# A change to a kernel

A Trainium2 kernel in raw Bass. Each change is traced through the code before it is run; then its result is given, and at the end why.

## The inputs

From the reference program:

~~~python
kernel_name = 'mk_decoder_preln_d2_seqx_r8_05be36'
~~~

The reference program's inputs, by name, type and shape:

~~~text
x: float32 [16, 64, 256]
ctx_1024: float32 [16, 64, 128]
mask_BxS2_bf1: bool [16, 64]
L0_attn_W_in: float32 [1280, 256]
L0_attn_W_dt: float32 [512, 128]
L0_attn_b_dt: float32 [512]
L0_attn_conv_w: float32 [512, 1, 4]
L0_attn_conv_b: float32 [512]
L0_attn_A_log: float32 [512, 16]
L0_attn_D_param: float32 [512]
L0_attn_W_out: float32 [256, 512]
L0_xattn_Wq: float32 [256, 2048]
L0_xattn_Wk: float32 [128, 2048]
L0_xattn_Wv: float32 [128, 2048]
L0_xattn_Wo: float32 [2048, 256]
L0_xattn_gq: float32 [128]
L0_xattn_gk: float32 [128]
L0_ffn_w_router: float32 [2, 256]
L0_ffn_w_fc: float32 [2, 1024, 256]
L0_ffn_w_proj: float32 [2, 256, 1024]
L1_attn_Wqkv: float32 [768, 256]
L1_attn_b_qkv: float32 [768]
L1_attn_Wout: float32 [256, 256]
L1_attn_b_out: float32 [256]
L1_xattn_Wq: float32 [256, 2048]
L1_xattn_Wk: float32 [128, 1024]
L1_xattn_Wv: float32 [128, 1024]
L1_xattn_Wo: float32 [2048, 256]
L1_ffn_w_gate: float32 [1024, 256]
L1_ffn_w_up: float32 [1024, 256]
L1_ffn_w_down: float32 [256, 1024]
~~~

## The kernel

This version passes the check below. Parts that the changes do not touch are left out, as marked.

~~~python
from contextlib import ExitStack
import concourse.bass as bass
from concourse import mybir
F32 = mybir.dt.float32
BF16 = mybir.dt.bfloat16
U8 = mybir.dt.uint8
ALU = mybir.AluOpType
ACT = mybir.ActivationFunctionType
AX = mybir.AxisListType
B, S, D = 16, 64, 256
TOK = B * S
NT = TOK // 128
KH = D // 128
HALF = TOK // 2
EPS = 1e-5
DI, DXB, DST, DCONV, DTR = 512, 64, 16, 4, 128
NK = DI // 128
CD, HD, NH = 128, 128, 16
NKV = 8
HID = 1024
HB = HID // 128
HDS = D // NH
M_X, M_B, M_C, M_DT = DI, 2 * DI, 2 * DI + DXB, 3 * DI + DXB
M_COLS = M_DT + DTR
MAGIC = 1.5 * 2.0 ** 23
NEG = -1e30
QSCALE = float(HD) ** -0.5
LOG1P_SPLIT = 2.0 ** -8
class Counted:
    def __init__(self, sem):
        self.sem, self.n = sem, 0
# ... lines 32 to 41 left out
def program(nc, io, out):
    ctx = ExitStack()
    with ctx:
        def sb(name, shape, dt=F32):
            return ctx.enter_context(nc.sbuf_tensor(name, shape, dt))
        sems = {}
        def sem(name):
            if name not in sems:
                sems[name] = ctx.enter_context(nc.semaphore(name))
            return sems[name]
        ident = sb("ident", [128, 128])
        identb = sb("identb", [128, 128], BF16)
        ones = sb("ones", [128, 128])
        sel_b = sb("sel_b", [96, 32, 128], BF16)
        sel_c = sb("sel_c", [96, 4, 128], BF16)
# ... lines 57 to 66 left out
        a_log = sb("a_log", [128, NK, DST])
        mpar = sb("mpar", [128, NK, 8])
        qkb = sb("qkb", [128, 4])
        ps = ctx.enter_context(nc.psum_tensor("ps", [128, 8, 512], F32))
        region = {"A": sb("region_a", [128, 48 * 256]), "B": sb("region_b", [128, 48 * 256]),
                  "C": sb("region_c", [128, 64 * 256])}
        def view(name, kb, shape, dt=F32, rows=128):
            size = 4 if dt == F32 else 2 if dt == BF16 else 1
            n = 1
            for d in shape:
                n *= d
            a = int(kb * 256)
            words = n * size // 4
            v = region[name][0:rows, a:a + words]
            if dt != F32:
                v = v.bitcast(dt)
            if len(shape) == 2:
                v = v.rearrange("p (a b) -> p a b", b=shape[1])
            if len(shape) == 3:
                v = v.rearrange("p (a b c) -> p a b c", b=shape[1], c=shape[2])
            return v
        eps_col = small[:, 0:1]
        one_col = small[:, 1:2]
        gq_col, gk_col, g_col = small[:, 3:4], small[:, 4:5], small[:, 5:6]
        m_win = view("B", 0, [KH, M_COLS])
        m_wdt = view("B", 14, [DI])
        m_wout = view("B", 16, [NK, D])
        m_sb = view("B", 20, [2, TOK], BF16, 96)
        m_sc = view("B", 24, [4, TOK], BF16, 96)
        m_part = [view("B", 32 + 2 * i, [TOK], BF16) for i in range(3)]
        m_rest = view("B", 38, [TOK])
        m_dtl = view("B", 42, [TOK])
        m_da = [view("C", 4 * i, [B, S]) for i in range(2)]
        m_dbu = [view("C", 8 + 4 * i, [TOK]) for i in range(2)]
        m_h = [view("C", 16 + 4 * i, [TOK]) for i in range(2)]
        m_hc = [view("C", 24 + 4 * i, [TOK]) for i in range(2)]
        m_u = view("C", 32, [TOK])
        m_delta = view("C", 36, [B, S])
        m_du = view("C", 40, [TOK])
        m_zs = view("C", 44, [TOK])
        m_yg = view("C", 48, [NK, TOK])
        wq = view("A", 0, [KH, NH * HD])
        wk = view("A", 16, [NH * HD])
        wvT = view("A", 24, [NH, CD])
# ... lines 111 to 162 left out
        t_r = view("C", 40, [HID])
        def tiles2(a):
            return ps[:, a, :].rearrange("p (t n) -> p t n", t=2)
        def pair(a):
            return ps[:, a:a + 2, :].rearrange("p a n -> p (a n)")
        def spread(col8):
            return col8.unsqueeze(2).to_broadcast([128, NT, S])
        def head_order(layer):
            order = [(("wvo", i, 0), "dve") for i in range(NH // 2)]
            if layer == 1:
                order += [(("wqk", i, 0), "act") for i in range(NH // 2)]
            for i in range(NH // 2 + 1):
                if i < NH // 2:
                    for a in range(2):
                        order += [(("q", 2 * i + a, c), "act") for c in range(2)]
                        if layer == 0:
                            order += [(("k", 2 * i + a, c), "act") for c in range(2)]
                            order += [(("ss", 2 * i + a, c), "act") for c in range(2)]
                            order += [(("qn", 2 * i + a, 0), "act")]
                if i >= 1:
                    order += [(("pT", i - 1, a), "dve") for a in range(2)]
                    order += [(("o", i - 1, n), "act") for n in range(4)]
            return order
        TURNS = [work_turns(head_order(0)), work_turns(head_order(1))]
        block = ctx.enter_context(nc.Block())
        @block.sync
        def _(sp):
            def load(dst, src, name):
                sp.dma_start(dst, src).then_inc(sem(name), 16)
            for g in range(4):
                load(x[:, 2 * g:2 * g + 2, :], io["x"][:, 2 * g:2 * g + 2, :], f"ld_rows{g}")
# ... lines 194 to 201 left out
            load(m_wout, io["m_wout"], "ld_m")
            load(wvT, io["x0_wvT"], "ld_x0")
            load(wo, io["x0_wo"], "ld_x0")
            load(wq, io["x0_wq"], "ld_x0")
            load(wk, io["x0_wk"], "ld_x0")
            load(ctxT[:, :], io["ctxT"], "ld_x0")
            load(ctxn[:, :, :], io["ctxn"], "ld_x0")
            for k in range(-1, NK):
                sp.wait_ge(sem("m_parts"), k + 2)
                if k < 0:
                    for part in range(3):
                        for a in range(2):
                            load(m_sb[32 * part:32 * part + 32, a, :], m_part[part][32 * a:32 * a + 32, :], "ld_sb")
                    sp.wait_ge(sem("ld_sb"), 96)
                else:
                    if k > 0:
                        sp.wait_ge(sem("m_c"), DST * k)
                    for part in range(3):
                        for a in range(4):
                            load(m_sc[32 * part:32 * part + 32, a, :], m_part[part][32 * a:32 * a + 32, :], "ld_sc")
            sp.wait_ge(sem("ln_xn"), 2 * NT)
            for name, dst in (("f_router", f_router), ("f_fc", f_fc), ("f_proj", f_proj)):
                load(dst, io[name], "ld_f")
            load(a_wqkv, io["a_wqkv"], "ld_a")
            load(a_wout, io["a_wout"], "ld_a")
            sp.wait_ge(sem("ln_xn"), 3 * NT)
            load(a_bias, io["a_bias"], "ld_a")
            load(a_bv, io["a_bv"].partition_broadcast(128), "ld_a")
            load(a_bo, io["a_bo"].partition_broadcast(128), "ld_a")
            for name, dst in (("x1_wvT", wvT1), ("x1_wo", wo1), ("x1_wqT", wqT1), ("x1_wkT", wkT1)):
                load(dst, io[name], "ld_x1")
            sp.wait_ge(sem("ln_xn"), 4 * NT)
            for i, name in enumerate(("t_gate", "t_up", "t_down")):
                load(t_w[i], io[name], "ld_t")
            sp.wait_ge(sem("ln_xn"), 5 * NT)
            load(mask_u8, io["mask"].partition_broadcast(128), "ld_x1m")
            for t in range(NT):
                sp.wait_ge(sem("y_done"), t + 1)
                sp.dma_start(out[:, t, :], x[:, t, :]).then_inc(sem("st_out"), 16)
            sp.wait_ge(sem("st_out"), 16 * NT)
        @block.gpsimd
        def _(pool):
# ... lines 244 to 251 left out
            for i in range(3):
# ... lines 253 to 255 left out
                pool.wait_ge(step.sem, step.n)
                pool.tensor_scalar(t_wq[i], t_w[i], MAGIC, None, ALU.subtract).then_inc(sem("t_wq"), 1)
        @block.scalar
        def _(act):
            step = Counted(sem("act_step"))
            def after(ins):
                step.on(ins)
                act.wait_ge(step.sem, step.n)
            def norm_rows(ln, transposed=True):
                for g in range(4):
                    act.wait_ge(sem("ln_var"), 4 * ln + g + 1)
                    r = rstd[:, 2 * g:2 * g + 2]
                    after(act.activation(r, mv[:, 2 * g:2 * g + 2, 1], ACT.Ln, bias=eps_col))
                    act.activation(r, r, ACT.Exp, scale=-0.5).then_inc(sem("ln_rstd"), 1)
                if transposed:
                    for g in range(4):
                        act.wait_ge(sem("ln_tr"), 4 * ln + g + 1)
                        act.activation(xnT[:, :, 256 * g:256 * g + 256], tiles2(g), ACT.Copy)\
                            .then_inc(sem("ln_T"), 1)
            def exp_tables():
                act.preload_act_table_set("natural_log_exp_and_others")
            exp_tables()
            act.wait_ge(sem("ready"), 1)
            norm_rows(0)
            act.wait_ge(sem("ld_const"), 160)
            act.activation(a_log[:, :, :], a_log[:, :, :], ACT.Exp).then_inc(sem("m_aexp"), 1)
            def split(bank, rows):
                p0, p1 = m_part[0][0:rows], m_part[1][0:rows]
                act.activation(p0, pair(bank)[0:rows], ACT.Copy).then_inc(sem("m_p0"), 1)
            for k in range(NK):
                base = 6 + 4 * (k - 1) if k else 0
                if k == 0:
                    act.wait_ge(sem("m_proj"), 1)
                    act.activation(m_dtl, pair(0), ACT.Copy).then_inc(sem("m_dtl"), 1)
                    act.wait_ge(sem("m_proj"), 2)
                    split(2, 64)
                    act.wait_ge(sem("m_r1"), 1)
                    act.activation(m_part[1][0:64], m_rest[0:64], ACT.Copy).then_inc(sem("m_p1"), 1)
                    base = 2
                    act.wait_ge(sem("ld_sb"), 96)
                else:
                    act.wait_ge(sem("ld_sc"), 192 * k)
                act.wait_ge(sem("m_proj"), base + 1)
                split(4, 128)
                act.wait_ge(sem("m_r1"), k + 2)
                act.activation(m_part[1], m_rest, ACT.Copy).then_inc(sem("m_p1"), 1)
                act.wait_ge(sem("m_proj"), base + 3)
                act.activation(m_zs, pair(2), ACT.Silu).then_inc(sem("m_zs"), 1)
                act.wait_ge(sem("m_conv"), k + 1)
                act.activation(m_u, m_h[0], ACT.Silu, bias=mpar[:, k, 4:5]).then_inc(sem("m_u"), 1)
                exp_tables()
                act.wait_ge(sem("m_proj"), base + 4)
                act.wait_ge(sem("m_b2"), 1)
                act.activation(m_dbu[0], pair(4), ACT.Identity, bias=mpar[:, k, 7:8]).then_inc(sem("m_dtx"), 1)
                after(act.activation(m_dbu[1], pair(4), ACT.Abs, bias=mpar[:, k, 7:8]))
                after(act.activation(m_hc[0], m_dbu[1], ACT.Exp, scale=-1.0))
                act.activation(m_hc[1], m_hc[0], ACT.Ln, bias=one_col).then_inc(sem("m_ln"), 1)
                act.wait_ge(sem("m_delta"), k + 1)
                for n in range(DST):
                    u = DST * k + n
                    if u >= 2:
                        act.wait_ge(sem("m_scan"), u - 1)
                    act.activation(m_da[n % 2][:, :, 1:S], m_delta[:, :, 1:S], ACT.Exp,
                                   scale=a_log[:, k, n:n + 1]).then_inc(sem("m_da"), 1)
            def cross(layer):
                turns, tag = TURNS[layer], f"x{layer}"
                filled, freed = sem(tag + "_filled"), sem(tag + "_free_act")
                def bank(job):
                    w = turns[job][0]
                    act.wait_ge(filled, w + 1)
                    return ps[:, 6 + w % 2, :]
                if layer == 1:
                    for i in range(NH // 2):
                        b = bank(("wqk", i, 0))
                        act.activation(wqk[:, 2 * i:2 * i + 2].rearrange("p a b c -> p (a b c)"), b,
                                       ACT.Copy).then_inc(freed, 1)
                def exps(i):
                    act.wait_ge(sem(tag + "_shift"), i + 1)
                    act.activation(sm_e, sm_t, ACT.Exp).then_inc(sem(tag + "_exp"), 1)
                def queries(h):
                    for c in range(2):
                        b = bank(("q", h, c))
                        if layer == 0:
                            act.activation(q_sq[:, c * HALF:c * HALF + HALF], b, ACT.Square)
                            a = h % 2 * TOK + c * HALF
                            act.activation(q_T[:, a:a + HALF], b, ACT.Copy).then_inc(freed, 1)
                        else:
                            dst = q_T.rearrange("p (b a q) -> p b a q", a=2, q=S)[:, 8 * c:8 * c + 8, h % 2, :]
                            act.activation(dst, b.rearrange("p (b q) -> p b q", q=S), ACT.Copy).then_inc(freed, 1)
                def keys(h):
                    if h >= 1:
# ... lines 347 to 421 left out
            for t in range(NT + 1):
# ... lines 423 to 429 left out
                if t >= 1:
                    act.wait_ge(sem("t_htr"), t)
                    act.activation(t_hqT, ps[:, 4, :].bitcast(BF16).rearrange("p (k n) -> p k n", k=HB),
                                   ACT.Copy).then_inc(sem("t_hT"), 1)
        @block.tensor
        def _(pe):
            def norm_rows(ln):
                for g in range(4):
                    pe.wait_ge(sem("ln_xn"), 8 * ln + 2 * g + 2)
                    for k in range(KH):
                        for a in range(2):
                            last = pe.transpose(tiles2(g)[:, k, 128 * a:128 * a + 128],
                                                xn[:, 2 * g + a, 128 * k:128 * k + 128], ident[:, :])
                    last.then_inc(sem("ln_tr"), 1)
                pe.wait_ge(sem("ln_T"), 4 * ln + 4)
            pe.wait_ge(sem("ld_const"), 160)
            norm_rows(0)
            pe.wait_ge(sem("ld_m"), 64)
            def project(bank, lhs, rows=128, rhs=None, halves=KH):
                for c in range(2):
                    for k in range(halves):
                        last = pe.matmul(ps[0:rows, bank + c, :], lhs(k),
                                         (rhs if rhs is not None else xnT[:, k, :])[:, c * HALF:c * HALF + HALF],
                                         start=(k == 0), stop=(k == halves - 1))
                last.then_inc(sem("m_proj"), 1)
            for kk in range(NK):
                if kk == 0:
                    project(0, lambda k: m_win[:, k, M_DT:M_COLS])
                    project(2, lambda k: m_win[:, k, M_B:M_C], 64)
                else:
                    pe.wait_ge(sem("m_scan"), DST * kk)
                    pe.wait_ge(sem("m_hc"), DST * kk)
                project(4, lambda k: m_win[:, k, M_C + 128 * kk:M_C + 128 * kk + 128])
                if kk == 0:
                    pe.wait_ge(sem("m_dtl"), 1)
                project(0, lambda k: m_win[:, k, M_X + 128 * kk:M_X + 128 * kk + 128])
                pe.wait_ge(sem("m_r1"), 1)
                project(2, lambda k: m_win[:, k, 128 * kk:128 * kk + 128])
                pe.wait_ge(sem("m_r1"), kk + 2)
                project(4, lambda k: m_wdt[:, 128 * kk:128 * kk + 128], 128, m_dtl, 1)
                pe.wait_ge(sem("ld_sb"), 96)
                pe.wait_ge(sem("ld_sc"), 192 * (kk + 1))
                def put_b(n):
                    u = DST * kk + n
                    if n >= 2:
                        pe.wait_ge(sem("m_dbu"), u - 1)
                    r = u % 32
                    for c in range(2):
                        last = pe.matmul(ps[:, 2 * (n % 2) + c, :], sel_b[:, r, :],
                                         m_sb[:, u // 32, c * HALF:c * HALF + HALF], start=True, stop=True)
                    last.then_inc(sem("m_b"), 1)
                pe.wait_ge(sem("m_conv"), kk + 1)
                pe.wait_ge(sem("m_zs"), kk + 1)
                put_b(0)
                pe.wait_ge(sem("m_ln"), kk + 1)
                for n in range(DST + 1):
                    u = DST * kk + n
                    if n + 1 < DST:
                        put_b(n + 1)
                    if n < DST:
                        if n >= 1:
                            pe.wait_ge(sem("m_hc"), u)
                        for c in range(2):
                            last = pe.matmul(ps[:, 4 + c, :], sel_c[:, n % 4, :],
                                             m_sc[:, n // 4, c * HALF:c * HALF + HALF], start=True, stop=True)
                        last.then_inc(sem("m_c"), 1)
                    if n >= 1:
                        pe.wait_ge(sem("m_hc"), u)
                        if n == 1 and kk >= 1:
                            pe.wait_ge(sem("m_yd"), kk)
                        for c in range(2):
                            last = pe.matmul(ps[:, 6 + c, :], ident[:, :],
                                             m_hc[(n - 1) % 2][:, c * HALF:c * HALF + HALF],
                                             start=(n == 1), stop=(n == DST))
                        last.then_inc(sem("m_y"), 1)
            pe.wait_ge(sem("m_yg"), NK)
            for t in range(NT):
                for k in range(NK):
                    last = pe.matmul(tiles2(t // 2)[:, t % 2, :], m_yg[:, k, 128 * t:128 * t + 128], m_wout[:, k, :],
                                     start=(k == 0), stop=(k == NK - 1))
                last.then_inc(sem("m_out"), 1)
            def cross(layer):
                turns, tag = TURNS[layer], f"x{layer}"
                by_turn = {w: (by, n) for w, by, n in turns.values()}
                pe.wait_ge(sem("ld_" + tag), 96 if layer == 0 else 64)
                def bank(job):
                    w = turns[job][0]
                    if w >= 2:
# ... lines 518 to 772 left out
        def _(dve):
            step = Counted(sem("dve_step"))
            def after(ins):
                step.on(ins)
                dve.wait_ge(step.sem, step.n)
            def norm_rows(ln, ready=None):
                def scale(g):
                    dve.wait_ge(sem("ln_rstd"), 4 * ln + g + 1)
                    for t in (2 * g, 2 * g + 1):
                        dve.tensor_scalar(xn[:, t, :], x[:, t, :], mv[:, t, 0:1], rstd[:, t:t + 1],
                                          ALU.subtract, ALU.mult).then_inc(sem("ln_xn"), 1)
                for g in range(4):
                    if ln == 0:
                        dve.wait_ge(sem(f"ld_rows{g}"), 16)
                    if ready is not None:
                        dve.wait_ge(ready[0], ready[1][g])
                        after(dve.tensor_tensor(x[:, 2 * g:2 * g + 2, :], tiles2(g), x[:, 2 * g:2 * g + 2, :],
                                                ALU.add))
                    for t in (2 * g, 2 * g + 1):
                        last = dve.bn_stats(stats[:, t, :], x[:, t, :])
                    after(last)
                    for t in (2 * g, 2 * g + 1):
                        last = dve.bn_aggr(mv[:, t, :], stats[:, t, :])
                    last.then_inc(sem("ln_var"), 1)
                    if g >= 1:
                        scale(g - 1)
                scale(3)
            dve.memset(eps_col, EPS)
            dve.memset(one_col, 1.0).then_inc(sem("ready"), 1)
            norm_rows(0)
            for i in range(2):
                after(dve.memset(m_da[i][:, :, 0:1], 0.0))
            dve.wait_ge(sem("ld_const"), 160)
            dve.tensor_scalar(mpar[:, :, 7:8], mpar[:, :, 6:7], 2.0, None, ALU.mult).then_inc(sem("m_b2"), 1)
            dve.wait_ge(sem("m_aexp"), 1)
            after(dve.tensor_scalar(a_log[:, :, :], a_log[:, :, :], -1.0, None, ALU.mult))
            def split(bank, rows, count):
                rest = m_rest[0:rows]
                dve.wait_ge(sem("m_p0"), count)
                dve.tensor_tensor(rest, pair(bank)[0:rows], m_part[0][0:rows], ALU.subtract)\
                    .then_inc(sem("m_r1"), 1)
                dve.wait_ge(sem("m_p1"), count)
                dve.tensor_tensor(m_part[2][0:rows], rest, m_part[1][0:rows], ALU.subtract)\
                    .then_inc(sem("m_parts"), 1)
            for k in range(NK):
                base = 2 if k == 0 else 6 + 4 * (k - 1)
                if k == 0:
                    split(2, 64, 1)
                    dve.wait_ge(sem("ld_sb"), 96)
                else:
                    dve.wait_ge(sem("ld_sc"), 192 * k)
                split(4, 128, k + 2)
                dve.wait_ge(sem("m_proj"), base + 2)
                raw = pair(0).rearrange("p (b t) -> p b t", t=S)
                acc = m_h[0].rearrange("p (b t) -> p b t", t=S)
                after(dve.tensor_scalar(m_h[0], pair(0), mpar[:, k, DCONV - 1:DCONV], None, ALU.mult))
                for lag in range(1, DCONV):
                    ins = dve.scalar_tensor_tensor(out=acc[:, :, lag:], in0=raw[:, :, :S - lag],
                                                   scalar=mpar[:, k, DCONV - 1 - lag:DCONV - lag],
                                                   in1=acc[:, :, lag:], op0=ALU.mult, op1=ALU.add)
                    if lag < DCONV - 1:
                        after(ins)
                ins.then_inc(sem("m_conv"), 1)
                dve.wait_ge(sem("m_ln"), k + 1)
                e, ln1 = m_hc[0], m_hc[1]
                after(dve.tensor_scalar(m_h[1], e, 1.0 / 3.0, -0.5, ALU.mult, ALU.add))
                after(dve.tensor_tensor(m_h[1], m_h[1], e, ALU.mult))
                after(dve.scalar_tensor_tensor(out=m_h[1], in0=m_h[1], scalar=1.0, in1=e, op0=ALU.add, op1=ALU.mult))
                dve.wait_ge(sem("m_u"), k + 1)
                after(dve.tensor_scalar(m_dbu[1], e, LOG1P_SPLIT, None, ALU.is_lt))
                after(dve.copy_predicated(ln1, m_dbu[1].bitcast(mybir.dt.uint32), m_h[1]))
                after(dve.scalar_tensor_tensor(out=m_delta.rearrange("p b t -> p (b t)"), in0=m_dbu[0], scalar=0.0,
                                               in1=ln1, op0=ALU.max, op1=ALU.add))
                dve.tensor_tensor(m_du, m_delta.rearrange("p b t -> p (b t)"), m_u, ALU.mult)\
                    .then_inc(sem("m_delta"), 1)
                dve.wait_ge(sem("m_delta"), k + 1)
                for n in range(DST):
                    u = DST * k + n
                    dve.wait_ge(sem("m_b"), u + 1)
                    dve.tensor_tensor(m_dbu[n % 2], pair(2 * (n % 2)), m_du, ALU.mult).then_inc(sem("m_dbu"), 1)
                    dve.wait_ge(sem("m_dbu"), u + 1)
                    dve.wait_ge(sem("m_da"), u + 1)
                    dve.tensor_tensor_scan(m_h[n % 2], m_da[n % 2].rearrange("p b t -> p (b t)"), m_dbu[n % 2], 0.0,
                                           ALU.mult, ALU.add).then_inc(sem("m_scan"), 1)
                    dve.wait_ge(sem("m_scan"), u + 1)
                    dve.wait_ge(sem("m_c"), u + 1)
                    if u >= 2:
                        dve.wait_ge(sem("m_y"), u - 1)
                    dve.tensor_tensor(m_hc[n % 2], pair(4), m_h[n % 2], ALU.mult).then_inc(sem("m_hc"), 1)
                dve.wait_ge(sem("m_y"), DST * (k + 1))
                dve.scalar_tensor_tensor(out=m_yg[:, k, :], in0=m_u, scalar=mpar[:, k, 5:6], in1=pair(6),
                                         op0=ALU.mult, op1=ALU.add).then_inc(sem("m_yd"), 1)
                dve.wait_ge(sem("m_yd"), k + 1)
                dve.wait_ge(sem("m_zs"), k + 1)
                dve.tensor_tensor(m_yg[:, k, :], m_yg[:, k, :], m_zs, ALU.mult).then_inc(sem("m_yg"), 1)
            def cross(layer):
                turns, tag = TURNS[layer], f"x{layer}"
                filled, freed = sem(tag + "_filled"), sem(tag + "_free_dve")
                def bank(job):
                    w = turns[job][0]
                    dve.wait_ge(filled, w + 1)
                    return ps[:, 6 + w % 2, :]
                for i in range(NH // 2):
                    b = bank(("wvo", i, 0))
                    dve.tensor_copy(wvo[:, 2 * i:2 * i + 2, :], b.rearrange("p (a n) -> p a n", a=2)).then_inc(freed, 1)
                top, den = small[:, 128:144], small[:, 144:160]
                def over_keys(col16):
                    return col16.unsqueeze(2).to_broadcast([128, B, S])
                def shift(i):
                    s = pair(4).rearrange("p (a b) -> p a b", b=S)
                    dve.wait_ge(sem(tag + "_s"), i + 1)
                    if layer == 0:
                        dve.wait_ge(sem("x0_rq"), 2 * i + 2)
                        ins = dve.tensor_tensor(sm_t, s, over_keys(small[:, 112:128]), ALU.mult)
                    else:
                        ins = dve.scalar_tensor_tensor(out=sm_t, in0=s, scalar=QSCALE, in1=mask_add,
                                                       op0=ALU.mult, op1=ALU.add)
                    ins.then_inc(sem(tag + "_t"), 1)
                    dve.wait_ge(sem(tag + "_t"), i + 1)
                    after(dve.tensor_reduce(top, sm_t, AX.X, ALU.max))
                    dve.tensor_tensor(sm_t, sm_t, over_keys(top), ALU.subtract).then_inc(sem(tag + "_shift"), 1)
                def divide(i):
                    dve.wait_ge(sem(tag + "_exp"), i + 1)
                    if layer == 1:
                        after(dve.tensor_tensor(sm_e, sm_e, mask_f, ALU.mult))
                    after(dve.tensor_reduce(den, sm_e, AX.X, ALU.add))
                    if layer == 1:
                        after(dve.tensor_scalar(den, den, 1e-30, None, ALU.max))
                    after(dve.reciprocal(den, den))
                    dve.tensor_tensor(sm_t, sm_e, over_keys(den), ALU.mult).then_inc(sem(tag + "_p"), 1)
                for i in range(NH // 2 + 1):
                    if i >= 1:
                        shift(i - 1)
                        divide(i - 1)
                    if i < NH // 2 and layer == 0:
                        for a in range(2):
                            for c in range(2):
                                cs = slice(c * HALF, c * HALF + HALF)
                                dve.wait_ge(sem("x0_rk"), 2 * (2 * i + a) + c + 1)
                                dve.tensor_tensor(k_T[a][:, cs], k_gain[:, cs], k_rn[:, cs], ALU.mult)\
                                    .then_inc(sem("x0_kT"), 1)
                    if i >= 1:
                        for a in range(2):
                            dve.tensor_copy(p_T[:, a, :], bank(("pT", i - 1, a))).then_inc(freed, 1)
# ... lines 917 to 1048 left out
    def kparts(a):
        return a.reshape(-1, 128, a.shape[1]).transpose(1, 0, 2)
# ... lines 1051 to 1061 left out
    mpar = np.concatenate([i["L0_attn_conv_w"].reshape(DI, DCONV), i["L0_attn_conv_b"][:, None],
                           i["L0_attn_D_param"][:, None], i["L0_attn_b_dt"][:, None], zero], axis=1)
# ... lines 1064 to 1066 left out
    sel_b = np.repeat((row == np.arange(32)[None, :])[:, :, None], 128, axis=2)
    sel_c = row[:, :, None] == 4 * (np.arange(128)[None, None, :] // 16) + np.arange(4)[None, :, None]
# ... lines 1069 to 1100 left out
def kernel(**inputs):
# ... lines 1102 to 1105 left out
    arrays, io = {}, {}
    for name, a in layouts({k: np.asarray(v) for k, v in inputs.items()}).items():
        arrays[f"in_{name}"] = a
        io[name] = nc.dram_tensor(f"in_{name}", a.shape, mybir.dt.from_np(a.dtype), kind="ExternalInput").ap()
    out = nc.dram_tensor("out_x", (128, NT, D), F32, kind="ExternalOutput").ap()
# ... lines 1111 to 1114 left out
~~~

## The check

Each version is built for the chip and then run in the instruction-level simulator with its race detector on. The run must end, and the outputs must be finite and agree with the reference within bounds. A version can fail by a data race, a semaphore race, a deadlock, NaN or inf, wrong values, a read of memory that it has not written, or a refusal by the build. The simulator fills memory that was never written with NaN and refuses most reads of bytes that still belong to an earlier tile.

## Change 1, to the kernel above

~~~diff
--- before.py
+++ after.py
@@ -92,19 +92,17 @@
         m_wdt = view("B", 14, [DI])
         m_wout = view("B", 16, [NK, D])
         m_sb = view("B", 20, [2, TOK], BF16, 96)
-        m_sc = view("B", 24, [4, TOK], BF16, 96)
-        m_part = [view("B", 32 + 2 * i, [TOK], BF16) for i in range(3)]
-        m_rest = view("B", 38, [TOK])
-        m_dtl = view("B", 42, [TOK])
+        m_sc = [view("B", 24 + 8 * i, [4, TOK], BF16, 96) for i in range(2)]
+        m_part = [view("B", 40 + 2 * i, [TOK], BF16) for i in range(3)]
+        m_rest, m_dtl, m_e, m_ln, m_dtx, m_acc = [view("A", 4 * i, [TOK]) for i in range(6)]
         m_da = [view("C", 4 * i, [B, S]) for i in range(2)]
         m_dbu = [view("C", 8 + 4 * i, [TOK]) for i in range(2)]
         m_h = [view("C", 16 + 4 * i, [TOK]) for i in range(2)]
         m_hc = [view("C", 24 + 4 * i, [TOK]) for i in range(2)]
-        m_u = view("C", 32, [TOK])
-        m_delta = view("C", 36, [B, S])
-        m_du = view("C", 40, [TOK])
-        m_zs = view("C", 44, [TOK])
-        m_yg = view("C", 48, [NK, TOK])
+        m_u = view("C", 32, [NK, TOK])
+        m_delta = [view("C", 48 + 4 * i, [B, S]) for i in range(2)]
+        m_du = view("C", 56, [TOK])
+        m_zs = view("C", 60, [TOK])
         wq = view("A", 0, [KH, NH * HD])
         wk = view("A", 16, [NH * HD])
         wvT = view("A", 24, [NH, CD])
@@ -167,6 +165,19 @@
             return ps[:, a:a + 2, :].rearrange("p a n -> p (a n)")
         def spread(col8):
             return col8.unsqueeze(2).to_broadcast([128, NT, S])
+        def proj_no(what, k):
+            if what == "low rank":
+                return 1
+            if what == "B":
+                return 2
+            if k == 0 and what != "z":
+                return {"u": 3, "C": 4, "dt": 5}[what]
+            if what == "z":
+                return 9 + 4 * k if k < NK - 1 else 6 + 4 * k
+            return 5 + 4 * (k - 1) + {"dt": 1, "u": 2, "C": 3}[what]
+        PROJ_PAIR = {"u": 4, "C": 6, "dt": 0}
+        def proj_pair(what, k):
+            return PROJ_PAIR[what] if k == 0 and what != "z" else 6
         def head_order(layer):
             order = [(("wvo", i, 0), "dve") for i in range(NH // 2)]
             if layer == 1:
@@ -202,8 +213,6 @@
             load(m_wout, io["m_wout"], "ld_m")
             load(wvT, io["x0_wvT"], "ld_x0")
             load(wo, io["x0_wo"], "ld_x0")
-            load(wq, io["x0_wq"], "ld_x0")
-            load(wk, io["x0_wk"], "ld_x0")
             load(ctxT[:, :], io["ctxT"], "ld_x0")
             load(ctxn[:, :, :], io["ctxn"], "ld_x0")
             for k in range(-1, NK):
@@ -214,11 +223,15 @@
                             load(m_sb[32 * part:32 * part + 32, a, :], m_part[part][32 * a:32 * a + 32, :], "ld_sb")
                     sp.wait_ge(sem("ld_sb"), 96)
                 else:
-                    if k > 0:
-                        sp.wait_ge(sem("m_c"), DST * k)
+                    if k >= 2:
+                        sp.wait_ge(sem("m_hc"), DST * (k - 1))
                     for part in range(3):
                         for a in range(4):
-                            load(m_sc[32 * part:32 * part + 32, a, :], m_part[part][32 * a:32 * a + 32, :], "ld_sc")
+                            load(m_sc[k % 2][32 * part:32 * part + 32, a, :], m_part[part][32 * a:32 * a + 32, :], "ld_sc")
+            sp.wait_ge(sem("m_delta"), NK)
+            sp.wait_ge(sem("m_u"), NK)
+            load(wq, io["x0_wq"], "ld_x0")
+            load(wk, io["x0_wk"], "ld_x0")
             sp.wait_ge(sem("ln_xn"), 2 * NT)
             for name, dst in (("f_router", f_router), ("f_fc", f_fc), ("f_proj", f_proj)):
                 load(dst, io[name], "ld_f")
@@ -279,44 +292,70 @@
             norm_rows(0)
             act.wait_ge(sem("ld_const"), 160)
             act.activation(a_log[:, :, :], a_log[:, :, :], ACT.Exp).then_inc(sem("m_aexp"), 1)
-            def split(bank, rows):
-                p0, p1 = m_part[0][0:rows], m_part[1][0:rows]
-                act.activation(p0, pair(bank)[0:rows], ACT.Copy).then_inc(sem("m_p0"), 1)
-            for k in range(NK):
-                base = 6 + 4 * (k - 1) if k else 0
+            def done(what, k):
+                act.wait_ge(sem("m_proj"), proj_no(what, k))
+                return pair(proj_pair(what, k))
+            def part0(src, rows, count):
+                if count == 1:
+                    act.wait_ge(sem("ld_sb"), 96)
+                if count >= 2:
+                    act.wait_ge(sem("ld_sc"), 192 * (count - 1))
+                act.activation(m_part[0][0:rows], src[0:rows], ACT.Copy).then_inc(sem("m_p0"), 1)
+            def part1(rows, count):
+                act.wait_ge(sem("m_r1"), count + 1)
+                act.activation(m_part[1][0:rows], m_rest[0:rows], ACT.Copy).then_inc(sem("m_p1"), 1)
+            def step_in(k):
+                src = done("dt", k)
                 if k == 0:
-                    act.wait_ge(sem("m_proj"), 1)
-                    act.activation(m_dtl, pair(0), ACT.Copy).then_inc(sem("m_dtl"), 1)
-                    act.wait_ge(sem("m_proj"), 2)
-                    split(2, 64)
-                    act.wait_ge(sem("m_r1"), 1)
-                    act.activation(m_part[1][0:64], m_rest[0:64], ACT.Copy).then_inc(sem("m_p1"), 1)
-                    base = 2
-                    act.wait_ge(sem("ld_sb"), 96)
+                    act.wait_ge(sem("m_b2"), 1)
                 else:
-                    act.wait_ge(sem("ld_sc"), 192 * k)
-                act.wait_ge(sem("m_proj"), base + 1)
-                split(4, 128)
-                act.wait_ge(sem("m_r1"), k + 2)
-                act.activation(m_part[1], m_rest, ACT.Copy).then_inc(sem("m_p1"), 1)
-                act.wait_ge(sem("m_proj"), base + 3)
-                act.activation(m_zs, pair(2), ACT.Silu).then_inc(sem("m_zs"), 1)
+                    act.wait_ge(sem("m_delta"), k)
+                act.activation(m_dtx, src, ACT.Identity, bias=mpar[:, k, 7:8])
+                act.activation(m_e, src, ACT.Abs, bias=mpar[:, k, 7:8]).then_inc(sem("m_ax"), 1)
+            def step_log(k):
+                act.wait_ge(sem("m_ax"), k + 1)
+                after(act.activation(m_e, m_e, ACT.Exp, scale=-1.0))
+                act.activation(m_ln, m_e, ACT.Ln, bias=one_col).then_inc(sem("m_ln"), 1)
+            def channels(k):
                 act.wait_ge(sem("m_conv"), k + 1)
-                act.activation(m_u, m_h[0], ACT.Silu, bias=mpar[:, k, 4:5]).then_inc(sem("m_u"), 1)
-                exp_tables()
-                act.wait_ge(sem("m_proj"), base + 4)
-                act.wait_ge(sem("m_b2"), 1)
-                act.activation(m_dbu[0], pair(4), ACT.Identity, bias=mpar[:, k, 7:8]).then_inc(sem("m_dtx"), 1)
-                after(act.activation(m_dbu[1], pair(4), ACT.Abs, bias=mpar[:, k, 7:8]))
-                after(act.activation(m_hc[0], m_dbu[1], ACT.Exp, scale=-1.0))
-                act.activation(m_hc[1], m_hc[0], ACT.Ln, bias=one_col).then_inc(sem("m_ln"), 1)
-                act.wait_ge(sem("m_delta"), k + 1)
-                for n in range(DST):
-                    u = DST * k + n
-                    if u >= 2:
-                        act.wait_ge(sem("m_scan"), u - 1)
-                    act.activation(m_da[n % 2][:, :, 1:S], m_delta[:, :, 1:S], ACT.Exp,
-                                   scale=a_log[:, k, n:n + 1]).then_inc(sem("m_da"), 1)
+                act.activation(m_u[:, k, :], m_acc, ACT.Silu, bias=mpar[:, k, 4:5]).then_inc(sem("m_u"), 1)
+            act.wait_ge(sem("m_proj"), 1)
+            act.activation(m_dtl, pair(0), ACT.Copy).then_inc(sem("m_dtl"), 1)
+            act.wait_ge(sem("m_proj"), 2)
+            part0(pair(2), 64, 0)
+            part1(64, 0)
+            part0(done("C", 0), 128, 1)
+            part1(128, 1)
+            step_in(0)
+            step_log(0)
+            channels(0)
+            exp_tables()
+            for u in range(NK * DST):
+                k, n = u // DST, u % DST
+                if n == 0:
+                    act.wait_ge(sem("m_delta"), k + 1)
+                if u >= 2:
+                    act.wait_ge(sem("m_scan"), u - 1)
+                act.activation(m_da[n % 2][:, :, 1:S], m_delta[k % 2][:, :, 1:S], ACT.Exp,
+                               scale=a_log[:, k, n:n + 1]).then_inc(sem("m_da"), 1)
+                if k < NK - 1:
+                    if n == 2:
+                        step_in(k + 1)
+                    if n == 3:
+                        step_log(k + 1)
+                    if n == 10:
+                        part0(done("C", k + 1), 128, k + 2)
+                    if n == 12:
+                        part1(128, k + 2)
+                    if n == DST - 1:
+                        channels(k + 1)
+                if n == DST - 1:
+                    z = done("z", k)
+                    act.wait_ge(sem("m_yg"), k)
+                    if k < NK - 1:
+                        act.wait_ge(sem("m_delta"), k + 2)
+                    act.activation(m_zs, z, ACT.Silu).then_inc(sem("m_zs"), 1)
+                    exp_tables()
             def cross(layer):
                 turns, tag = TURNS[layer], f"x{layer}"
                 filled, freed = sem(tag + "_filled"), sem(tag + "_free_act")
@@ -445,67 +484,90 @@
             pe.wait_ge(sem("ld_const"), 160)
             norm_rows(0)
             pe.wait_ge(sem("ld_m"), 64)
-            def project(bank, lhs, rows=128, rhs=None, halves=KH):
-                for c in range(2):
+            def project(pair_at, lhs, rows=128, rhs=None, halves=KH, cs=(0, 1)):
+                for c in cs:
                     for k in range(halves):
-                        last = pe.matmul(ps[0:rows, bank + c, :], lhs(k),
+                        last = pe.matmul(ps[0:rows, pair_at + c, :], lhs(k),
                                          (rhs if rhs is not None else xnT[:, k, :])[:, c * HALF:c * HALF + HALF],
                                          start=(k == 0), stop=(k == halves - 1))
-                last.then_inc(sem("m_proj"), 1)
-            for kk in range(NK):
-                if kk == 0:
-                    project(0, lambda k: m_win[:, k, M_DT:M_COLS])
-                    project(2, lambda k: m_win[:, k, M_B:M_C], 64)
+                if cs[-1] == 1:
+                    last.then_inc(sem("m_proj"), 1)
+            def steps(k):
+                project(proj_pair("dt", k), lambda _: m_wdt[:, 128 * k:128 * k + 128], 128, m_dtl, 1)
+            def columns(what, k, cs=(0, 1)):
+                a = {"u": M_X, "C": M_C, "z": 0}[what] + 128 * k
+                project(proj_pair(what, k), lambda kh: m_win[:, kh, a:a + 128], cs=cs)
+            project(0, lambda k: m_win[:, k, M_DT:M_COLS])
+            project(2, lambda k: m_win[:, k, M_B:M_C], 64)
+            columns("u", 0)
+            columns("C", 0)
+            pe.wait_ge(sem("m_dtl"), 1)
+            steps(0)
+            def put_b(u):
+                if u == 0:
+                    pe.wait_ge(sem("m_ax"), 1)
+                    pe.wait_ge(sem("ld_sb"), 96)
                 else:
-                    pe.wait_ge(sem("m_scan"), DST * kk)
-                    pe.wait_ge(sem("m_hc"), DST * kk)
-                project(4, lambda k: m_win[:, k, M_C + 128 * kk:M_C + 128 * kk + 128])
-                if kk == 0:
-                    pe.wait_ge(sem("m_dtl"), 1)
-                project(0, lambda k: m_win[:, k, M_X + 128 * kk:M_X + 128 * kk + 128])
-                pe.wait_ge(sem("m_r1"), 1)
-                project(2, lambda k: m_win[:, k, 128 * kk:128 * kk + 128])
-                pe.wait_ge(sem("m_r1"), kk + 2)
-                project(4, lambda k: m_wdt[:, 128 * kk:128 * kk + 128], 128, m_dtl, 1)
-                pe.wait_ge(sem("ld_sb"), 96)
-                pe.wait_ge(sem("ld_sc"), 192 * (kk + 1))
-                def put_b(n):
-                    u = DST * kk + n
-                    if n >= 2:
-                        pe.wait_ge(sem("m_dbu"), u - 1)
-                    r = u % 32
-                    for c in range(2):
-                        last = pe.matmul(ps[:, 2 * (n % 2) + c, :], sel_b[:, r, :],
-                                         m_sb[:, u // 32, c * HALF:c * HALF + HALF], start=True, stop=True)
-                    last.then_inc(sem("m_b"), 1)
-                pe.wait_ge(sem("m_conv"), kk + 1)
-                pe.wait_ge(sem("m_zs"), kk + 1)
-                put_b(0)
-                pe.wait_ge(sem("m_ln"), kk + 1)
-                for n in range(DST + 1):
-                    u = DST * kk + n
-                    if n + 1 < DST:
-                        put_b(n + 1)
-                    if n < DST:
-                        if n >= 1:
-                            pe.wait_ge(sem("m_hc"), u)
-                        for c in range(2):
-                            last = pe.matmul(ps[:, 4 + c, :], sel_c[:, n % 4, :],
-                                             m_sc[:, n // 4, c * HALF:c * HALF + HALF], start=True, stop=True)
-                        last.then_inc(sem("m_c"), 1)
-                    if n >= 1:
-                        pe.wait_ge(sem("m_hc"), u)
-                        if n == 1 and kk >= 1:
-                            pe.wait_ge(sem("m_yd"), kk)
-                        for c in range(2):
-                            last = pe.matmul(ps[:, 6 + c, :], ident[:, :],
-                                             m_hc[(n - 1) % 2][:, c * HALF:c * HALF + HALF],
-                                             start=(n == 1), stop=(n == DST))
-                        last.then_inc(sem("m_y"), 1)
+                    pe.wait_ge(sem("m_dbu"), u)
+                for c in range(2):
+                    last = pe.matmul(ps[:, c, :], sel_b[:, u % 32, :], m_sb[:, u // 32, c * HALF:c * HALF + HALF],
+                                     start=True, stop=True)
+                last.then_inc(sem("m_b"), 1)
+            def put_c(u):
+                k, n = u // DST, u % DST
+                if u == 0:
+                    pe.wait_ge(sem("m_r1"), 1)
+                else:
+                    pe.wait_ge(sem("m_hc"), u)
+                if n == 0:
+                    pe.wait_ge(sem("ld_sc"), 192 * (k + 1))
+                for c in range(2):
+                    last = pe.matmul(ps[:, 2 + c, :], sel_c[:, n % 4, :],
+                                     m_sc[k % 2][:, n // 4, c * HALF:c * HALF + HALF], start=True, stop=True)
+                last.then_inc(sem("m_c"), 1)
+            def add_state(u):
+                k, n = u // DST, u % DST
+                pe.wait_ge(sem("m_hc"), u + 1)
+                if u == 0:
+                    pe.wait_ge(sem("m_conv"), 1)
+                elif n == 0:
+                    pe.wait_ge(sem("m_yd"), k)
+                for c in range(2):
+                    last = pe.matmul(ps[:, 4 + c, :], ident[:, :], m_hc[n % 2][:, c * HALF:c * HALF + HALF],
+                                     start=(n == 0), stop=(n == DST - 1))
+                last.then_inc(sem("m_y"), 1)
+            put_b(0)
+            for u in range(NK * DST):
+                k, n = u // DST, u % DST
+                put_c(u)
+                if u >= 1:
+                    add_state(u - 1)
+                if u + 1 < NK * DST:
+                    put_b(u + 1)
+                if k < NK - 1:
+                    if n == 1:
+                        if k == 0:
+                            pe.wait_ge(sem("m_r1"), 2)
+                        else:
+                            pe.wait_ge(sem("m_zs"), k)
+                        steps(k + 1)
+                    if n in (3, 4):
+                        pe.wait_ge(sem("m_ax"), k + 2)
+                        columns("u", k + 1, (n - 3,))
+                    if n in (7, 9):
+                        pe.wait_ge(sem("m_conv"), k + 2)
+                        columns("C", k + 1, ((n - 7) // 2,))
+                if n in (12, 14):
+                    if k < NK - 1:
+                        pe.wait_ge(sem("m_r1"), k + 3)
+                    else:
+                        pe.wait_ge(sem("m_zs"), k)
+                    columns("z", k, ((n - 12) // 2,))
+            add_state(NK * DST - 1)
             pe.wait_ge(sem("m_yg"), NK)
             for t in range(NT):
                 for k in range(NK):
-                    last = pe.matmul(tiles2(t // 2)[:, t % 2, :], m_yg[:, k, 128 * t:128 * t + 128], m_wout[:, k, :],
+                    last = pe.matmul(tiles2(t // 2)[:, t % 2, :], m_u[:, k, 128 * t:128 * t + 128], m_wout[:, k, :],
                                      start=(k == 0), stop=(k == NK - 1))
                 last.then_inc(sem("m_out"), 1)
             def cross(layer):
@@ -806,26 +868,25 @@
             dve.tensor_scalar(mpar[:, :, 7:8], mpar[:, :, 6:7], 2.0, None, ALU.mult).then_inc(sem("m_b2"), 1)
             dve.wait_ge(sem("m_aexp"), 1)
             after(dve.tensor_scalar(a_log[:, :, :], a_log[:, :, :], -1.0, None, ALU.mult))
-            def split(bank, rows, count):
-                rest = m_rest[0:rows]
-                dve.wait_ge(sem("m_p0"), count)
-                dve.tensor_tensor(rest, pair(bank)[0:rows], m_part[0][0:rows], ALU.subtract)\
+            def done(what, k):
+                dve.wait_ge(sem("m_proj"), proj_no(what, k))
+                return pair(proj_pair(what, k))
+            def rest_of(src, rows, count):
+                dve.wait_ge(sem("m_p0"), count + 1)
+                dve.tensor_tensor(m_rest[0:rows], src[0:rows], m_part[0][0:rows], ALU.subtract)\
                     .then_inc(sem("m_r1"), 1)
-                dve.wait_ge(sem("m_p1"), count)
-                dve.tensor_tensor(m_part[2][0:rows], rest, m_part[1][0:rows], ALU.subtract)\
+            def last_part(rows, count):
+                dve.wait_ge(sem("m_r1"), count + 1)
+                dve.wait_ge(sem("m_p1"), count + 1)
+                dve.tensor_tensor(m_part[2][0:rows], m_rest[0:rows], m_part[1][0:rows], ALU.subtract)\
                     .then_inc(sem("m_parts"), 1)
-            for k in range(NK):
-                base = 2 if k == 0 else 6 + 4 * (k - 1)
-                if k == 0:
-                    split(2, 64, 1)
-                    dve.wait_ge(sem("ld_sb"), 96)
-                else:
-                    dve.wait_ge(sem("ld_sc"), 192 * k)
-                split(4, 128, k + 2)
-                dve.wait_ge(sem("m_proj"), base + 2)
-                raw = pair(0).rearrange("p (b t) -> p b t", t=S)
-                acc = m_h[0].rearrange("p (b t) -> p b t", t=S)
-                after(dve.tensor_scalar(m_h[0], pair(0), mpar[:, k, DCONV - 1:DCONV], None, ALU.mult))
+            def convolve(k):
+                src = done("u", k)
+                raw = src.rearrange("p (b t) -> p b t", t=S)
+                acc = m_acc.rearrange("p (b t) -> p b t", t=S)
+                if k:
+                    dve.wait_ge(sem("m_u"), k)
+                after(dve.tensor_scalar(m_acc, src, mpar[:, k, DCONV - 1:DCONV], None, ALU.mult))
                 for lag in range(1, DCONV):
                     ins = dve.scalar_tensor_tensor(out=acc[:, :, lag:], in0=raw[:, :, :S - lag],
                                                    scalar=mpar[:, k, DCONV - 1 - lag:DCONV - lag],
@@ -833,38 +894,62 @@
                     if lag < DCONV - 1:
                         after(ins)
                 ins.then_inc(sem("m_conv"), 1)
+            def softplus(k):
                 dve.wait_ge(sem("m_ln"), k + 1)
-                e, ln1 = m_hc[0], m_hc[1]
-                after(dve.tensor_scalar(m_h[1], e, 1.0 / 3.0, -0.5, ALU.mult, ALU.add))
-                after(dve.tensor_tensor(m_h[1], m_h[1], e, ALU.mult))
-                after(dve.scalar_tensor_tensor(out=m_h[1], in0=m_h[1], scalar=1.0, in1=e, op0=ALU.add, op1=ALU.mult))
-                dve.wait_ge(sem("m_u"), k + 1)
-                after(dve.tensor_scalar(m_dbu[1], e, LOG1P_SPLIT, None, ALU.is_lt))
-                after(dve.copy_predicated(ln1, m_dbu[1].bitcast(mybir.dt.uint32), m_h[1]))
-                after(dve.scalar_tensor_tensor(out=m_delta.rearrange("p b t -> p (b t)"), in0=m_dbu[0], scalar=0.0,
-                                               in1=ln1, op0=ALU.max, op1=ALU.add))
-                dve.tensor_tensor(m_du, m_delta.rearrange("p b t -> p (b t)"), m_u, ALU.mult)\
-                    .then_inc(sem("m_delta"), 1)
-                dve.wait_ge(sem("m_delta"), k + 1)
-                for n in range(DST):
-                    u = DST * k + n
-                    dve.wait_ge(sem("m_b"), u + 1)
-                    dve.tensor_tensor(m_dbu[n % 2], pair(2 * (n % 2)), m_du, ALU.mult).then_inc(sem("m_dbu"), 1)
-                    dve.wait_ge(sem("m_dbu"), u + 1)
-                    dve.wait_ge(sem("m_da"), u + 1)
-                    dve.tensor_tensor_scan(m_h[n % 2], m_da[n % 2].rearrange("p b t -> p (b t)"), m_dbu[n % 2], 0.0,
-                                           ALU.mult, ALU.add).then_inc(sem("m_scan"), 1)
-                    dve.wait_ge(sem("m_scan"), u + 1)
-                    dve.wait_ge(sem("m_c"), u + 1)
-                    if u >= 2:
-                        dve.wait_ge(sem("m_y"), u - 1)
-                    dve.tensor_tensor(m_hc[n % 2], pair(4), m_h[n % 2], ALU.mult).then_inc(sem("m_hc"), 1)
+                poly, below = m_zs, m_rest
+                after(dve.tensor_scalar(poly, m_e, 1.0 / 3.0, -0.5, ALU.mult, ALU.add))
+                after(dve.tensor_tensor(poly, poly, m_e, ALU.mult))
+                after(dve.scalar_tensor_tensor(out=poly, in0=poly, scalar=1.0, in1=m_e, op0=ALU.add, op1=ALU.mult))
+                dve.wait_ge(sem("m_p1"), k + 1)
+                after(dve.tensor_scalar(below, m_e, LOG1P_SPLIT, None, ALU.is_lt))
+                after(dve.copy_predicated(m_ln, below.bitcast(mybir.dt.uint32), poly))
+                if k >= 2:
+                    dve.wait_ge(sem("m_da"), DST * (k - 1))
+                dve.scalar_tensor_tensor(out=m_delta[k % 2].rearrange("p b t -> p (b t)"), in0=m_dtx, scalar=0.0,
+                                         in1=m_ln, op0=ALU.max, op1=ALU.add).then_inc(sem("m_delta"), 1)
+            def finish_block(k):
                 dve.wait_ge(sem("m_y"), DST * (k + 1))
-                dve.scalar_tensor_tensor(out=m_yg[:, k, :], in0=m_u, scalar=mpar[:, k, 5:6], in1=pair(6),
+                dve.scalar_tensor_tensor(out=m_u[:, k, :], in0=m_u[:, k, :], scalar=mpar[:, k, 5:6], in1=pair(4),
                                          op0=ALU.mult, op1=ALU.add).then_inc(sem("m_yd"), 1)
                 dve.wait_ge(sem("m_yd"), k + 1)
                 dve.wait_ge(sem("m_zs"), k + 1)
-                dve.tensor_tensor(m_yg[:, k, :], m_yg[:, k, :], m_zs, ALU.mult).then_inc(sem("m_yg"), 1)
+                dve.tensor_tensor(m_u[:, k, :], m_u[:, k, :], m_zs, ALU.mult).then_inc(sem("m_yg"), 1)
+            rest_of(pair(2), 64, 0)
+            last_part(64, 0)
+            convolve(0)
+            rest_of(done("C", 0), 128, 1)
+            last_part(128, 1)
+            softplus(0)
+            for u in range(NK * DST):
+                k, n = u // DST, u % DST
+                if n == 0:
+                    dve.wait_ge(sem("m_u"), k + 1)
+                    dve.wait_ge(sem("m_delta"), k + 1)
+                    after(dve.tensor_tensor(m_du, m_delta[k % 2].rearrange("p b t -> p (b t)"), m_u[:, k, :],
+                                            ALU.mult))
+                dve.wait_ge(sem("m_b"), u + 1)
+                dve.tensor_tensor(m_dbu[n % 2], pair(0), m_du, ALU.mult).then_inc(sem("m_dbu"), 1)
+                dve.wait_ge(sem("m_dbu"), u + 1)
+                dve.wait_ge(sem("m_da"), u + 1)
+                dve.tensor_tensor_scan(m_h[n % 2], m_da[n % 2].rearrange("p b t -> p (b t)"), m_dbu[n % 2], 0.0,
+                                       ALU.mult, ALU.add).then_inc(sem("m_scan"), 1)
+                if n == 0 and k:
+                    finish_block(k - 1)
+                dve.wait_ge(sem("m_scan"), u + 1)
+                dve.wait_ge(sem("m_c"), u + 1)
+                if u >= 2:
+                    dve.wait_ge(sem("m_y"), u - 1)
+                dve.tensor_tensor(m_hc[n % 2], pair(2), m_h[n % 2], ALU.mult).then_inc(sem("m_hc"), 1)
+                if k < NK - 1:
+                    if n == 5:
+                        convolve(k + 1)
+                    if n == 7:
+                        softplus(k + 1)
+                    if n == 11:
+                        rest_of(done("C", k + 1), 128, k + 2)
+                    if n == 13:
+                        last_part(128, k + 2)
+            finish_block(NK - 1)
             def cross(layer):
                 turns, tag = TURNS[layer], f"x{layer}"
                 filled, freed = sem(tag + "_filled"), sem(tag + "_free_dve")
~~~

### Trace

1. Hunks in order.
- Views: `m_sc` becomes two 8 KiB buffers at B 24 and 32, and `m_part` moves to B 40-46. `m_rest, m_dtl, m_e, m_ln, m_dtx, m_acc` take A 0-24. `m_u` becomes four blocks at C 32-48, `m_delta` two at C 48-56, `m_du` C 56, `m_zs` C 60; `m_yg` goes.
- `proj_no`, `proj_pair`: `m_proj` numbering and PSUM pairs.
- SP: `wq`/`wk` loads move after the loop; the `m_sc` reload wait becomes `m_hc`.
- ACT: one loop over 64 states with `step_in`, `step_log`, `channels`, `part0`, `part1`; new `m_ax`.
- PE: pair 0 holds B rows, 2 C rows, 4 the sum, 6 projections; half projections by `cs`; `m_out` reads `m_u`.
- DVE: `rest_of`, `last_part`, `convolve`, `softplus`, `finish_block` in one loop.

2. Space. `m_win` is 2*1728*4 = 13824 bytes, under 14 KiB. `m_sb` is 2*1024*2 = 4 KiB (B 20-24); `m_sc` ends at 40 and `m_part` at 46 of 48. C ends at exactly 64. In A, `wq` covers 0-16 and `wk` 16-24, while `wvT` starts at 24, so `wq` and `wk` collide with the six new buffers and `wvT` does not. The view of `wo` and other region A users are left out.

3. Is the late `wq`/`wk` load safe? The last `m_rest` reader is `last_part(128, 4)` at k=2, n=13, later than `softplus(3)` at n=7, so `m_delta` 4 alone is insufficient. SP at k=3 has already passed `sp.wait_ge(sem("m_parts"), k + 2)`, value 5, which is that very instruction. `m_dtl` is last read by `steps(3)`, which feeds `m_ax`, `m_ln` and `m_delta` 4. `m_acc` is last read by `channels(3)`, giving `m_u` 4. All bytes are dead. `ld_x0` still totals 6*16 = 96, and the PE wait for 96 is after `m_out`, so no cycle arises in the printed lines.

4. Projection numbers. PE issues low rank 1, B 2, u0 3, C0 4, dt0 5. Block 0 then gives dt1 6, u1 7, C1 8, z0 9; block 1 dt2 10 through z1 13; block 2 ends at 17; z3 is 18. `proj_no` gives 6, 7, 8 for k=1, `9 + 4 * k` for z0-z2, and 6+12 = 18 for z3. A half with `cs=(0,)` does not increment, so each number means both banks. The counts match.

5. Pair 6 reuse, block 0. C0 is read by ACT `part0`, then by DVE `rest_of` after `m_p0`; `steps(1)` waits `m_r1` 2. Are both dt reads covered? The increment sits on Abs, after Identity; ScalarE is strict FIFO by the Trainium skill's TensorE page, and `columns("u", 1)` waits `m_ax` 2. C1 waits `m_conv` 2, z0 waits `m_r1` 3, and dt2 waits `m_zs` 1. z3 waits `m_zs` 3. ACT and DVE never read one of these banks together, since `m_p0` separates them.

6. The other pairs. Pair 0: low rank is read before `m_dtl`, dt0 before `m_ax` 1, and `put_b(u)` waits `m_dbu` u. Pair 2: B is released by `m_r1` 1; `put_c(u)` waits `m_hc` u. Pair 4: u0 is released by `m_conv` 1, and `add_state(16k)` waits `m_yd` k. The final output matmuls in banks 0-3 wait `m_yg` 4, past every reader. No bank has two unsynchronised engines.

7. Could the single B bank pair deadlock? At PE u: `put_c(u)` needs `m_hc` u, `add_state(u-1)` the same, and `put_b(u+1)` needs `m_dbu` u+1. DVE makes `m_dbu` u+1 from `m_b` u+1, supplied by the preceding iteration's `put_b(u)`. At u=16 DVE does dbu and scan, then `finish_block(0)` waits `m_y` 16 and `m_zs` 1. `add_state(15)` is issued at PE u=16 after `put_c(16)`, needing only `m_hc` 16 and `ld_sc` 384. `m_zs` 1 comes from ACT at u=15, needing z0 (n=14), `m_delta` 2 (DVE n=7) and `m_conv` 2 (DVE n=5). The chain moves.

8. Other helpers in block 0. ACT n=10 needs C1 (PE n=9) and `ld_sc` 192; DVE n=11 needs `m_p0` 3; ACT n=12 needs `m_r1` 3; PE n=12 needs the same; DVE n=13 needs `m_p1` 3. ACT has issued `m_da` for its current state before each stop, so DVE can reach n=11. At u=63 z needs `m_yg` 3, from u=48, and `finish_block(3)` gets `m_y` 64 from the trailing `add_state`. No cycle is found.

9. Split storage and DMA. `part0` count 1 waits `ld_sb` 96; count c≥2 waits `192 * (c - 1)`, so all earlier reads of `m_part` landed. The shared `ld_sc` is not ambiguous: the next 12 DMAs follow `m_parts` c+1, itself after that full wait. Reloading `m_sc[0]` for k=2 waits `m_hc` 16, hence all block 0 `put_c` matmuls; k=3 waits 32.

10. `m_rest` also serves as `below`. For `softplus(k+1)`, `m_p1` k+2 covers ACT's read at count k+1. DVE's own `last_part` precedes, and the next `rest_of` follows at n=11. ACT's read is closed by `dve.wait_ge(sem("m_p1"), count + 1)` in `last_part`.

11. `m_zs` also serves as `poly`. `softplus(2)` in block 1 follows `finish_block(0)`, which reads z0. ACT writes z1 after `m_yg` 1 and `m_delta` 3, so after `softplus(2)`. For z3 only `m_yg` 3 is needed, as no softplus remains. For `softplus(0)`, `m_zs` is free.

12. Do `m_e`, `m_ln`, `m_dtx` survive long enough? `step_in(k+1)` waits `m_delta` k+1, the last operation of `softplus(k)`. `m_delta[k%2]` is overwritten by block k+2 after `m_da` 16*(k+1), exactly the end of ACT's reads of block k. `m_acc` is rewritten after `m_u`. The `m_b2` bias wait at k=0 stays.

13. Same-engine DVE reads after writes: each softplus step uses `after`; `m_du` follows `m_delta` and is itself under `after`; dbu, scan, `m_rest` and `finish_block` have explicit waits. In `finish_block` the in-place `m_u` write comes after `m_du` of that block and waits `m_yd` before the gate. PE reads `m_u` after `m_yg` 4. `m_hc` writes wait `m_y` u-1, covering `add_state(u-2)`.

14. Arithmetic is unchanged: same polynomial, mask, 2*b bias and zeroed first column of `m_da`. `exp_tables()` follows each Silu group. `copy_predicated` keeps a uint32 mask, and DVE takes one PSUM input per instruction.

15. Forecast: no fault follows from the printed lines. The riskiest new access is the DMA of `wq` over `m_rest`, closed by the SP wait for `m_parts` 5. Residual risk lies in left-out views and the Pool code. The version is expected to pass.

Verdict before the run: it passes the check (chance of passing: 87 in 100).

### Result

The version passed the check.

## Why change 1 passed

A near version failed with a data race:

~~~text
RaceCondition: Single-core race (core 0)
WRITE(region_c) without proper synchronization with prior op WRITE(region_c) which is Activation instruction #23, but this WRITE is only synchronized with Activation instructions through #22.
Prior Instruction I-291 : ACT Activation wait:S[m_conv]>=1 out=[dt.float32@region_c_set+8192:[[16384, 128], [1, 1024]]] in=[dt.float32@region_a_set+5120:[[12288, 128], [1, 1024]], dt.float32@mpar_set+4:[[32, 128], [1, 1]], 1, 0] func=ActivationFunctionType.Silu  update:S[m_u]++1
[cut]
~~~

From that version to this one:

~~~diff
--- before.py
+++ after.py
@@ -353,4 +353,6 @@
                     z = done("z", k)
                     act.wait_ge(sem("m_yg"), k)
+                    if k < NK - 1:
+                        act.wait_ge(sem("m_delta"), k + 2)
                     act.activation(m_zs, z, ACT.Silu).then_inc(sem("m_zs"), 1)
                     exp_tables()
@@ -895,5 +897,5 @@
             def softplus(k):
                 dve.wait_ge(sem("m_ln"), k + 1)
-                poly, below = m_dbu_spare(k), m_rest
+                poly, below = m_zs, m_rest
                 after(dve.tensor_scalar(poly, m_e, 1.0 / 3.0, -0.5, ALU.mult, ALU.add))
                 after(dve.tensor_tensor(poly, poly, m_e, ALU.mult))
@@ -906,6 +908,4 @@
                 dve.scalar_tensor_tensor(out=m_delta[k % 2].rearrange("p b t -> p (b t)"), in0=m_dtx, scalar=0.0,
                                          in1=m_ln, op0=ALU.max, op1=ALU.add).then_inc(sem("m_delta"), 1)
-            def m_dbu_spare(k):
-                return m_u[:, k, :]
             def finish_block(k):
                 dve.wait_ge(sem("m_y"), DST * (k + 1))
~~~

The easiest place to break was the scratch of `softplus`. `softplus(0)` starts on DVE after `dve.wait_ge(sem("m_ln"), k + 1)`, value 1. ACT issues `step_log(0)`, which raises `m_ln`, and only then `channels(0)`, so that wait says nothing about the Silu in `channels(0)`.

The near version used `m_u[:, k, :]` as `poly`. Its message names I-291, the Silu waiting `m_conv` 1 and writing region_c at 8192. That offset is 32*256 words, so block 0 of `m_u`. The other write is synchronized through Activation #22 only. The cut message does not name it; likely it is the first `poly` write, with #22 the Ln. The rule, two engines' writes to the same bytes need proper synchronization, comes from the message.

Here `poly, below = m_zs, m_rest`, so that overlap is gone, and the new sharing with ACT's gate is ordered both ways. `act.wait_ge(sem("m_delta"), k + 2)` holds z0 until `softplus(1)` has finished; likewise z1 waits for 3 and z2 for 4. In the other direction, `finish_block(0)` at u=16 waits `m_zs` 1 and reads z0 before `softplus(2)` at u=23 overwrites it; `finish_block(1)` at u=32 does the same before `softplus(3)` at u=39. A version with `m_zs` as scratch but without the `m_delta` wait: not run.

On a chip. No chip run of this version is shown, and a pass in the simulator leaves that open.

The trace in hindsight. Step 11 decided it: it paired `poly` in `m_zs` with the z writes and found `m_yg` 1 and `m_delta` 3 for z1; step 7 gives `m_delta` 2 for z0. Step 13 is false in "each softplus step uses `after`": five of the six operations do, and the last carries `.then_inc(sem("m_delta"), 1)`, waited on before `m_du`. The other counts recompute correctly. Step 15 chose the `wq` load over `m_rest` as riskiest; its wait for `m_parts` 5 is real, but the near run failed at the softplus scratch. Steps 2, 3 and 15 left unseen views and Pool code open; the pass settles that for the simulator only.

To carry over. When a restructured kernel borrows another value's buffer as scratch, check the owner's write against the borrower in both directions; a semaphore raised by an earlier ACT instruction, here `m_ln`, does not cover a later ACT write such as the Silu in `channels(0)`.
